# A change to a kernel

A Trainium2 kernel in Tile for eight cores. Each change is traced through the code before it is run; then its result is given, and at the end why.

## The inputs

From the reference program:

~~~python
kernel_name = 'mk_decoder_postln_d1_seqx_r8_92580d'
~~~

The reference program's inputs, by name, type and shape, before any split over the cores:

~~~text
x: bfloat16 [32, 56, 128]
ctx_1024: bfloat16 [32, 1500, 128]
L0_attn_w_qkv: bfloat16 [128, 384]
L0_attn_proj_matrix: bfloat16 [16, 8, 32]
L0_attn_w_out: bfloat16 [128, 128]
L0_attn_b_out: bfloat16 [128]
L0_xattn_Wq: bfloat16 [128, 128]
L0_xattn_bq: bfloat16 [128]
L0_xattn_Wk: bfloat16 [128, 128]
L0_xattn_bk: bfloat16 [128]
L0_xattn_Wv: bfloat16 [128, 128]
L0_xattn_bv: bfloat16 [128]
L0_xattn_Wo: bfloat16 [128, 128]
L0_xattn_bo: bfloat16 [128]
L0_ffn_W1: bfloat16 [128, 512]
L0_ffn_b1: bfloat16 [512]
L0_ffn_quantum_phases: bfloat16 [512]
L0_ffn_quantum_weights_real: bfloat16 [512]
L0_ffn_quantum_weights_imag: bfloat16 [512]
L0_ffn_W2: bfloat16 [512, 128]
L0_ffn_b2: bfloat16 [128]
~~~

## The kernel

This version passes the check below.

~~~python
import contextlib
import numpy as np
import ml_dtypes
import concourse.bass as bass
from concourse import mybir
BF = mybir.dt.bfloat16
F32 = mybir.dt.float32
ACT = mybir.ActivationFunctionType
ALU = mybir.AluOpType
ENG = mybir.EngineType
NQ = 56
NB = 4
KC = 125
NC = 12
EPS = 1e-5
MAGIC = 12582912.0
TWO_PI = float(2.0 * np.pi)
SCALE = float(1.0 / np.sqrt(8.0))
def input_shard_spec():
    core = ("core_a", "core_b", "hbm")
    return {"x": (core, None, None), "ctx_1024": (core, None, None)}
def _constants():
    p = np.arange(128)[:, None]
    ident = np.eye(128)
    kvmask = (p // 32 == (np.arange(32)[None] // 8)).astype(np.float32)
    pmask = (p // 8 == np.arange(16)[None]).astype(np.float32)
    eps = np.float32(1e-8)
    parts = []
    for _ in range(3):
        h = np.float32(ml_dtypes.bfloat16(eps))
        parts.append(h)
        eps = np.float32(eps - h)
    zep = np.zeros((128, 32))
    zep[0:3] = np.array(parts)[:, None]
    return np.concatenate([ident, kvmask, pmask, zep], 1).astype(ml_dtypes.bfloat16)
def kernel(tc, ins, outs):
    nc = tc.nc
    out = outs[0]
    x, ctx = ins["x"], ins["ctx_1024"]
    ca = nc.inline_tensor(_constants(), name="masks")
    with contextlib.ExitStack() as es:
        one = es.enter_context(tc.tile_pool(name="one", bufs=1))
        wk = es.enter_context(tc.tile_pool(name="wk", bufs=3))
        pp = es.enter_context(tc.tile_pool(name="pp", bufs=5))
        ps_o = es.enter_context(tc.tile_pool(name="ps_o", bufs=1, space=bass.MemoryType.PSUM))
        ps_m = es.enter_context(tc.tile_pool(name="ps_m", bufs=3, space=bass.MemoryType.PSUM))
        head = es.enter_context(contextlib.ExitStack())
        ps_h = head.enter_context(tc.tile_pool(name="ps_h", bufs=4, space=bass.MemoryType.PSUM))
        es.enter_context(tc.manual_schedule(engines={ENG.PE, ENG.Activation, ENG.DVE, ENG.Pool, ENG.SP}))
        tiles = []
        def mtile(shape, dtype, tag, name):
            tiles.append(name)
            return ps_m.tile(shape, dtype, tag=tag, name=name)
        def mm(o, l, r, start=True, stop=True, **kw):
            return nc.tensor.matmul(o, l, r, start=start, stop=stop, skip_group_check=True, **kw)
        def mmc(o, l, r, start=True, stop=True):
            m = l.shape[-1]
            for j in range(0, m, 32):
                e = min(j + 32, m)
                mm(o[j:e], l[:, j:e], r, start, stop)
        def vcopy(o, i):
            return nc.vector.tensor_copy(out=o, in_=i)
        def acopy(o, i):
            return nc.scalar.copy(out=o, in_=i)
        def flat(t):
            return t.rearrange("p a b -> p (a b)")
        xt = one.tile([128, 2, 128], BF, name="xt")
        nc.vector.memset(xt[:], 0.0)
        xv = x.rearrange("(a b) n d -> b n a d", b=2)
        csa = one.tile([128, 208], BF, name="csa")
        ident, kvmask, pmask = csa[:, 0:128], csa[:, 128:160], csa[:, 160:176]
        zep = csa[:, 176:208]
        wqkv = one.tile([128, 384], BF, name="wqkv")
        proj = one.tile([128, 32], BF, name="proj")
        wraw = one.tile([128, 4, 128], BF, name="wraw")
        wkraw = wraw[:, 3, :]
        wout = one.tile([128, 128], BF, name="wout")
        w1 = one.tile([128, 512], BF, name="w1")
        w2 = one.tile([128, 4, 128], BF, name="w2")
        rows = one.tile([32, 128], BF, name="rows")
        brow = one.tile([128, 3, 128], BF, name="brow")
        b1row = one.tile([128, 512], BF, name="b1row")
        nc.vector.memset(rows[:], 0.0)
        nc.vector.memset(brow[:], 0.0)
        KEY = [0, 0, 0, 4]
        cT = [one.tile([128, 1504], BF, name=f"cT{b}") for b in range(NB)]
        wT = one.tile([128, 3, 128], BF, name="wT")
        wvT, wqT, woT = (wT[:, i, :] for i in range(3))
        wkh = one.tile([128, 16, 128], BF, name="wkh")
        vv = [one.tile([128, NC, 8, 32], BF, name=f"vv{b}") for b in range(NB)]
        va = [one.tile([128, 4, 64], BF, name=f"va{b}") for b in range(NB)]
        def rows_of(b):
            return slice(64 * (b % 2), 64 * (b % 2) + NQ)
        crows = ctx.rearrange("b k d -> (b k) d")
        def load_ctx(b, lo, hi):
            r = 1500 * b - KEY[b]
            nc.sync.dma_start_transpose(out=cT[b][:, lo:hi], in_=crows[r + lo:r + hi])
        def load_w(e, i, n):
            e.dma_start(out=wraw[:, i, :], in_=ins["L0_xattn_" + n][:, :])
        nc.scalar.preload_act_table_set("natural_log_exp_and_others")
        nc.sync.dma_start(out=csa[:], in_=ca[:, :])
        nc.sync.dma_start(out=xt[0:NQ], in_=xv[0])
        nc.sync.dma_start(out=xt[64:64 + NQ], in_=xv[1])
        nc.gpsimd.dma_start(out=proj[:], in_=ins["L0_attn_proj_matrix"].rearrange("h d f -> (h d) f"))
        nc.sync.dma_start(out=wqkv[:], in_=ins["L0_attn_w_qkv"][:, :])
        load_w(nc.gpsimd, 3, "Wk")
        load_w(nc.gpsimd, 0, "Wv")
        load_w(nc.gpsimd, 1, "Wq")
        nc.gpsimd.dma_start(out=brow[0:1, 0, :], in_=ins["L0_attn_b_out"][None, :])
        nc.gpsimd.dma_start(out=rows[0:1, :], in_=ins["L0_xattn_bq"][None, :])
        load_ctx(0, 0, 752)
        load_ctx(0, 752, 1504)
        nc.sync.dma_start(out=wout[:], in_=ins["L0_attn_w_out"][:, :])
        nc.sync.dma_start(out=rows[1:2, :], in_=ins["L0_xattn_bv"][None, :])
        for i, n in enumerate(("quantum_phases", "quantum_weights_real", "quantum_weights_imag")):
            nc.sync.dma_start(out=rows[4 + 4 * i:8 + 4 * i, :], in_=ins["L0_ffn_" + n].rearrange("(c p) -> c p", p=128))
        load_ctx(1, 0, 1504)
        load_w(nc.sync, 2, "Wo")
        load_ctx(2, 0, 1504)
        load_ctx(3, 0, 1504)
        nc.sync.dma_start(out=brow[0:1, 1, :], in_=ins["L0_xattn_bo"][None, :])
        nc.sync.dma_start(out=brow[0:1, 2, :], in_=ins["L0_ffn_b2"][None, :])
        nc.gpsimd.memset(vv[0][:, :, :, 16:32], 1.0)
        for g in range(4):
            hs = slice(4 * g, 4 * g + 4)
            nc.gpsimd.tensor_tensor(out=wkh[:, hs], in0=wkraw.unsqueeze(1).broadcast_to([128, 4, 128]),
                                    in1=pmask[:, hs].unsqueeze(2).broadcast_to([128, 4, 128]), op=ALU.mult)
        for b in range(1, 4):
            nc.gpsimd.memset(vv[b][:, :, :, 16:32], 1.0)
        for b in (2, 3):
            nc.gpsimd.memset(va[b][:], 0.0)
            nc.gpsimd.memset(va[b][rows_of(b), :, 32:64], 1.0)
        nc.gpsimd.memset(b1row[:], 0.0)
        mhalf = one.tile([128, 1], F32, name="mhalf")
        nc.vector.memset(mhalf[:], -0.5)
        epsc = one.tile([128, 1], F32, name="epsc")
        nc.vector.memset(epsc[:], EPS)
        ones = one.tile([128, 128], BF, name="ones")
        nc.vector.memset(ones[:], 1.0)
        for b in range(2):
            nc.vector.memset(va[b][:], 0.0)
            nc.vector.memset(va[b][rows_of(b), :, 32:64], 1.0)
        x1b = one.tile([128, 2, 128], BF, name="x1b")
        x2b = one.tile([128, 2, 128], BF, name="x2b")
        x2T = one.tile([128, 2, 128], BF, name="x2T")
        frac = one.tile([128, 2, 4, 128], F32, name="frac")
        ob = one.tile([128, 2, 128], BF, name="ob")
        mine = one.tile([128, 2, 128], BF, name="mine")
        last = one.tile([128, 128], BF, name="last")
        got = one.tile([128, 8, 256], BF, name="got")
        gotl = one.tile([128, 8, 128], BF, name="gotl")
        nc.vector.memset(x1b[:], 0.0)
        pbd = one.tile([128, 16, 32], BF, name="pbd")
        vecs = one.tile([128, 32], F32, name="vecs")
        qbd = [one.tile([128, 16, NQ], BF, name=f"qbd{b}") for b in range(NB)]
        def rstd_of(mv, sl, on_act, name):
            rs = wk.tile([128, 1], F32, tag="rs", name="rs" + name)
            if on_act:
                nc.scalar.activation(out=rs[sl], in_=mv[sl, 1:2], func=ACT.Ln, bias=epsc[sl])
                nc.scalar.activation(out=rs[sl], in_=rs[sl], func=ACT.Exp, scale=-0.5)
            else:
                nc.gpsimd.tensor_scalar(out=rs[sl], in0=mv[sl, 1:2], scalar1=EPS, scalar2=None, op0=ALU.add)
                nc.gpsimd.tensor_tensor(out=rs[sl], in0=rs[sl], in1=mhalf[sl], op=ALU.pow)
            return rs
        def stats(r, sl, name):
            st = wk.tile([128, 6], F32, tag="st", name="st" + name)
            mv = wk.tile([128, 2], F32, tag="mv", name="mv" + name)
            nc.vector.bn_stats(out=st[sl], in_=r)
            nc.vector.bn_aggr(out=mv[sl], in_=st[sl])
            return mv
        def normed(o, py, sl, mv, rs):
            nc.vector.tensor_scalar(out=o, in0=py, scalar1=mv[sl, 0:1], scalar2=rs[sl], op0=ALU.subtract, op1=ALU.mult)
        def transpose(o, i, col):
            k, m = i.shape[0], i.shape[-1]
            idn = ident[0:k, 0:k] if k == 128 or i.base_partition() == 0 else ident[64:64 + k, 64:64 + k]
            if not col:
                return nc.tensor.transpose(o, i, idn)
            for j in range(0, m, 32):
                e = min(j + 32, m)
                nc.tensor.transpose(o[j:e], i[:, j:e], idn)
        def query(b, pq2, first, tile, tag):
            qs = wk.tile([128, NQ], BF, tag="qs", name="qs")
            nc.vector.tensor_scalar(out=qs[:], in0=pq2, scalar1=vecs[:, 0:1], scalar2=None, op0=ALU.add)
            if not first:
                yield 70, 200, 0
            for u in range(2):
                pg = tile([128, 8, NQ], F32, tag=tag, name="pg")
                for h in range(8):
                    (mm if first else mmc)(pg[:, h, :], wkh[:, 8 * u + h, :], qs[:])
                (acopy if first and u else vcopy)(qbd[b][:, 8 * u:8 * u + 8], pg[:])
                if not first or u:
                    yield 240, 540, 0
        qf = [one.tile([128, 4, 128], BF, name=f"qf{a}") for a in range(2)]
        kfs = [None, None]
        def features(a, first):
            t_ = (lambda o, i: nc.tensor.transpose(o, i, ident)) if first else (lambda o, i: transpose(o, i, True))
            m_ = mm if first else mmc
            tile, tag = (ps_h.tile, "h") if first else (mtile, "m")
            px = tile([128, 128], BF, tag=tag, name="px")
            t_(px[:], xt[:, a, :])
            xT = wk.tile([128, 128], BF, tag="xT", name="xT")
            vcopy(xT[:], px[:])
            yield 70, 150, 0
            pq = tile([128, 2, 128], F32, tag=tag, name="pq")
            m_(pq[:, 0, :], wqkv[:, 128:256], xT[:])
            m_(pq[:, 1, :], wqkv[:, 0:128], xT[:])
            pv = tile([128, 128], F32, tag=tag, name="pv")
            m_(pv[:], xT[:], wqkv[:, 256:384])
            kqT = wk.tile([128, 2, 128], BF, tag="kqT", name="kqT")
            cp = acopy if first else vcopy
            cp(kqT[:], pq[:])
            for b in (2 * a, 2 * a + 1):
                s = rows_of(b)
                cp(va[b][s, :, 0:32], pv[s].rearrange("p (c j) -> p c j", c=4))
            yield 200, 750, 0
            ke = wk.tile([128, 512], BF, tag="ke", name="ke")
            kr = wk.tile([128, 512], BF, tag="kr", name="kr")
            qe = wk.tile([128, 4, 128], BF, tag="qe", name="qe")
            if first:
                pk = [ps_h.tile([128, 256], F32, tag="h", name="pk") for i in range(2)]
                for i in range(2):
                    mm(pk[i][:], kqT[:, 0, :], flat(pbd[:, 8 * i:8 * i + 8, :]))
            else:
                pk = tile([128, 512], F32, tag=tag, name="pk")
                m_(pk[:], kqT[:, 0, :], flat(pbd[:]))
                nc.scalar.activation(out=ke[:], in_=pk[:], func=ACT.Exp)
                yield 260, 0, 1500
                nc.vector.tensor_scalar(out=ke[:], in0=ke[:], scalar1=1.0, scalar2=None, op0=ALU.min)
                nc.vector.scalar_tensor_tensor(out=kr[:], in0=pk[:], scalar=1.0, in1=ke[:], op0=ALU.add, op1=ALU.max)
            pf = tile([128, 4, 128], F32, tag=tag, name="pf")
            for c in range(4):
                m_(pf[:, c, :], flat(pbd[:, 4 * c:4 * c + 4, :]), kqT[:, 1, :])
            if first:
                for i in range(2):
                    ci, cj = slice(256 * i, 256 * i + 256), slice(256 - 256 * i, 512 - 256 * i)
                    nc.scalar.activation(out=ke[:, ci], in_=pk[i][:], func=ACT.Exp)
                    nc.vector.tensor_scalar(out=kr[:, cj], in0=pk[1 - i][:], scalar1=0.0, scalar2=None, op0=ALU.max)
                nc.vector.tensor_scalar(out=ke[:], in0=ke[:], scalar1=1.0, scalar2=None, op0=ALU.min)
            nc.scalar.activation(out=qe[:], in_=pf[:], func=ACT.Exp)
            kfs[a] = (ke, kr) if first else (kr,)
            yield 270, 950, 600
            nc.vector.tensor_scalar(out=qe[:], in0=qe[:], scalar1=1.0, scalar2=None, op0=ALU.min)
            for w in ((slice(0, 64), slice(64, 128)) if first else (slice(0, 128),)):
                nc.vector.scalar_tensor_tensor(out=qf[a][:, :, w], in0=pf[:, :, w], scalar=1.0, in1=qe[:, :, w],
                                               op0=ALU.add, op1=ALU.max)
                yield 0, 950, 0
        def attend(b, first):
            a, h, sl = b // 2, 64 * (b % 2), rows_of(b)
            w = sl
            tile, tag = (ps_h.tile, "h") if first else (mtile, "m")
            m_ = mm if first else mmc
            pkv = tile([128, 8, 32], F32, tag=tag, name="pkv")
            for c in range(4):
                for i, f in enumerate(kfs[a]):
                    m_(flat(pkv[:, 2 * c:2 * c + 2, :]), f[:, 128 * c:128 * c + 128], va[b][:, c, :],
                       i == 0 and (not first or c == 0), i == len(kfs[a]) - 1)
            km = wk.tile([128, 8, 32], BF, tag="kvm", name="kvm")
            nc.vector.tensor_tensor(out=km[:], in0=pkv[:], in1=kvmask.unsqueeze(1).broadcast_to([128, 8, 32]),
                                    op=ALU.mult)
            yield 140, 340, 0
            pa = tile([128, 2, NQ], F32, tag=tag, name="pa")
            for c in range(4):
                mm(pa[32 * c:32 * c + 32, 1, :], zep, ones[:, 0:NQ], True, False)
            for t in (1, 0):
                for c in range(4):
                    mm(pa[32 * c:32 * c + 32, t, :], km[:, 2 * c + t, :], qf[a][:, c, w], False, True)
            zr = wk.tile([128, NQ], F32, tag="zr", name="zr")
            nc.vector.reciprocal(out=zr[:], in_=pa[:, 1, :])
            aT = wk.tile([128, NQ], BF, tag="aT", name="aT")
            nc.vector.tensor_tensor(out=aT[:], in0=pa[:, 0, :], in1=zr[:], op=ALU.mult)
            if first:
                py = tile([128, 128], F32, tag=tag, name="py")
                m_(py[sl], ones[:, 0:NQ], brow[:, 0, :], True, False)
                m_(py[sl], ident[:, sl], xt[:, a, :], False, False)
            yield 110, 680, 0
            if not first:
                py = tile([128, 128], F32, tag=tag, name="py")
                m_(py[sl], ones[:, 0:NQ], brow[:, 0, :], True, False)
                m_(py[sl], ident[:, sl], xt[:, a, :], False, False)
            m_(py[sl], aT[:], wout[:], False, True)
            mv = stats(py[sl], sl, "a")
            rs = rstd_of(mv, sl, first, "a")
            if not first:
                yield 210, 400, 850
            normed(x1b[sl, a, :], py[sl], sl, mv, rs)
            yield 0, 320, 0
            pt = tile([128, 128], BF, tag=tag, name="pt")
            if first:
                nc.tensor.transpose(pt[:, sl], x1b[sl, a, :], ident[sl, sl])
            else:
                transpose(pt[:], x1b[:, a, :], True)
            x1T = wk.tile([128, NQ], BF, tag="x1T", name="x1T")
            vcopy(x1T[:], pt[:, sl])
            yield 70, 100, 0
            pq2 = tile([128, NQ], F32, tag=tag, name="pq2")
            m_(pq2[:], wqT, x1T[:])
            yield from query(b, pq2[:], first, tile, tag)
        def keys(b, c):
            return cT[b][:, KEY[b] + KC * c:KEY[b] + KC * c + KC]
        def values(b, first):
            for g in range(3):
                p = (ps_h.tile if first else mtile)([128, 4, 128], F32, tag="h" if first else "m", name="pvv")
                for c in range(4):
                    (mm if first else mmc)(p[:KC, c, :], keys(b, 4 * g + c), wvT)
                (acopy if first else vcopy)(vv[b][:KC, 4 * g:4 * g + 4, :, 0:16],
                                            p[:KC].rearrange("k c (g d) -> k c g d", d=16))
                yield 270, 600, 0
        turnb = one.tile([128, 4, NQ], F32, name="turnb")
        def after(b, po, last):
            a, h, sl = b // 2, 64 * (b % 2), rows_of(b)
            col = not last
            oc = wk.tile([128, 4, NQ], BF, tag="oc", name="oc")
            vcopy(flat(oc[:]), po[:])
            yield 0, 350, 0
            pot = mtile([128, 4, 4, 32], BF, tag="m", name="pot")
            for i in range(4):
                transpose(pot[sl, 2 * (i % 2) + i // 2].rearrange("p a b -> p (a b)"), oc[:, i, :], col)
            rec = wk.tile([128, 4, 4], F32, tag="rec", name="rec")
            nc.vector.reciprocal(out=rec[sl], in_=pot[sl, :, :, 16])
            o5 = ob[sl, a, :].rearrange("p (r j s d) -> p r j s d", r=2, j=4, s=2)
            for s in range(2):
                nc.vector.tensor_tensor(out=o5[:, :, :, s, :], in0=pot[sl, 2 * s:2 * s + 2, :, 8 * s:8 * s + 8],
                                        in1=rec[sl, 2 * s:2 * s + 2].unsqueeze(3).broadcast_to([NQ, 2, 4, 8]), op=ALU.mult)
            yield 270, 700, 0
            pt = mtile([128, 128], BF, tag="m", name="pto")
            if last:
                nc.tensor.transpose(pt[:, sl], ob[sl, a, :], ident[sl, sl])
            else:
                transpose(pt[:], ob[:, a, :], True)
            oT = wk.tile([128, NQ], BF, tag="oT", name="oT")
            nc.vector.tensor_scalar(out=oT[:], in0=pt[:, sl], scalar1=vecs[:, 1:2], scalar2=None, op0=ALU.add)
            yield 70, 200, 0
            py = mtile([128, 128], F32, tag="m", name="pyx")
            m_ = mmc if col else mm
            m_(py[sl], ones[:, 0:NQ], brow[:, 1, :], True, False)
            m_(py[sl], ident[:, sl], x1b[:, a, :], False, False)
            m_(py[sl], oT[:], woT, False, True)
            mv = stats(py[sl], sl, "b")
            rs = rstd_of(mv, sl, False, "b")
            yield 210, 400, 850
            normed(x2b[sl, a, :], py[sl], sl, mv, rs)
            yield 0, 320, 0
            pt = mtile([128, 128], BF, tag="m", name="ptx")
            if last:
                nc.tensor.transpose(pt[:, sl], x2b[sl, a, :], ident[sl, sl])
            else:
                transpose(pt[:], x2b[:, a, :], True)
            vcopy(x2T[:, a, sl], pt[:, sl])
            yield 70, 100, 0
            ph = mtile([128, 4, NQ], F32, tag="m", name="ph")
            for c in range(4):
                cs = slice(128 * c, 128 * c + 128)
                m_(ph[:, c, :], b1row[:, cs], ones[:, 0:NQ], True, False)
                m_(ph[:, c, :], w1[:, cs], x2T[:, a, sl], False, True)
            t = wk.tile([128, 4, NQ], F32, tag="t", name="t")
            n = wk.tile([128, 4, NQ], F32, tag="n", name="n")
            e = nc.vector if last else nc.gpsimd
            nc.vector.scalar_tensor_tensor(out=t[:], in0=ph[:], scalar=0.1 / TWO_PI, in1=turnb[:], op0=ALU.mult, op1=ALU.add)
            e.tensor_scalar(out=n[:], in0=t[:], scalar1=MAGIC, scalar2=MAGIC, op0=ALU.add, op1=ALU.subtract)
            e.tensor_tensor(out=frac[:, a, :, sl], in0=t[:], in1=n[:], op=ALU.subtract)
            yield 260, 350, 0
        turn = one.tile([128, 4], F32, name="turn")
        tmp = one.tile([128, 4], F32, name="tmp")
        sc = one.tile([128, 2, 4], F32, name="sc")
        def phases():
            p = nc.gpsimd
            p.tensor_scalar(out=turn[:], in0=vecs[:, 4:8], scalar1=1.0 / TWO_PI, scalar2=None, op0=ALU.mult)
            p.tensor_scalar(out=tmp[:], in0=turn[:], scalar1=MAGIC, scalar2=MAGIC, op0=ALU.add, op1=ALU.subtract)
            p.tensor_tensor(out=sc[:, 0, :], in0=turn[:], in1=tmp[:], op=ALU.subtract)
            p.tensor_scalar(out=sc[:, 1, :], in0=sc[:, 0, :], scalar1=0.25, scalar2=None, op0=ALU.add)
            p.tensor_copy(out=turnb[:], in_=sc[:, 0, :].unsqueeze(2).broadcast_to([128, 4, NQ]))
            p.tensor_scalar(out=tmp[:], in0=sc[:, 1, :], scalar1=MAGIC, scalar2=MAGIC, op0=ALU.add, op1=ALU.subtract)
            p.tensor_tensor(out=sc[:, 1, :], in0=sc[:, 1, :], in1=tmp[:], op=ALU.subtract)
        def load_vecs():
            pv = mtile([128, 32], BF, tag="m", name="pvec")
            nc.tensor.transpose(pv[:], rows[:], ident[0:32, 0:32])
            vcopy(vecs[:], pv[:])
        f0, s0, s1 = features(0, True), attend(0, True), attend(1, False)
        v0 = values(0, True)
        next(f0)
        for i in range(2):
            hs = slice(8 * i, 8 * i + 8)
            nc.vector.tensor_tensor(
                out=pbd[:, hs], in0=proj[:].unsqueeze(1).broadcast_to([128, 8, 32]),
                in1=pmask[:, hs].unsqueeze(2).broadcast_to([128, 8, 32]), op=ALU.mult)
        next(f0)
        next(f0)
        next(f0)
        next(s0)
        next(f0)
        pw = mtile([128, 2, 128], BF, tag="m", name="pw")
        for i in range(2):
            nc.tensor.transpose(pw[:, i, :], wraw[:, i, :], ident)
        acopy(wT[:, 0:2], pw[:])
        next(v0)
        next(s0)
        next(v0)
        load_vecs()
        next(s0)
        next(v0)
        next(s1)
        next(s0)
        next(s0)
        pw = mtile([128, 128], BF, tag="m", name="pwo")
        nc.tensor.transpose(pw[:], wraw[:, 2, :], ident)
        vcopy(woT, pw[:])
        phases()
        head.close()
        main = es.enter_context(contextlib.ExitStack())
        ps_s = main.enter_context(tc.tile_pool(name="ps_s", bufs=2, space=bass.MemoryType.PSUM, reuse_waits="tile"))
        STEP, OWN = 830, 580
        side = []
        clock = {"pe": 0, "dve": 0, "next": 0}
        freed = [0] * 3
        def add(deadline, g, ready=0, first=True):
            side.append([deadline, g, ready, first])
            side.sort(key=lambda e: (not e[3], e[0]))
        def part(e):
            took = len(tiles)
            try:
                p, d, late = next(e[1])
            except StopIteration:
                side.remove(e)
                return
            clock["pe"] += p
            clock["dve"] = max(clock["dve"], clock["pe"] + 250) + d if d else clock["dve"]
            e[2] = max(clock["dve"] if d else 0, clock["pe"] + 250) + 150 + late
            for _ in range(len(tiles) - took):
                freed.append(e[2] + (400 if late else 0))
        def step(i):
            clock["next"] = max(clock["pe"] - 100, clock["next"]) + STEP
            clock["pe"] = max(clock["pe"], clock["next"] - STEP) + OWN
            end = clock["next"]
            while clock["pe"] < end:
                able = [e for e in side if e[2] <= clock["pe"]]
                if not able or freed[-3] > clock["pe"]:
                    break
                part(able[0])
        def finish(deadline):
            while any(e[0] <= deadline for e in side):
                first = min((e for e in side if e[0] <= deadline), key=lambda e: e[2])
                clock["pe"] = max(clock["pe"], first[2])
                part(first)
        def both(f, *gs):
            yield from f
            for d, g in gs:
                add(d, g, clock["dve"])
        nc.gpsimd.dma_start(out=b1row[0:1, :], in_=ins["L0_ffn_b1"][None, :])
        nc.gpsimd.dma_start(out=w1[:], in_=ins["L0_ffn_W1"][:, :])
        nc.gpsimd.dma_start(out=w2[:], in_=ins["L0_ffn_W2"].rearrange("(c p) d -> p c d", p=128))
        def clears():
            for t in (ob, x2b):
                nc.vector.memset(t[:], 0.0)
                yield 0, 150, 0
            for h in (NQ, 64 + NQ):
                nc.vector.memset(x2T[:, :, h:h + 8], 0.0)
                nc.vector.memset(frac[:, :, :, h:h + 8], 0.0)
                yield 0, 200, 0
            for t in (mine, last):
                nc.vector.memset(t[:], 0.0)
                yield 0, 150, 0
        add(12, clears(), 0, False)
        add(12, s1)
        add(11.5, values(1, False), 0, False)
        add(22, both(features(1, False), (24, attend(2, False)), (36, attend(3, False))))
        add(23, values(2, False), 0, False)
        add(35, values(3, False), 0, False)
        pend = []
        cur = [None]
        def flush():
            b, c, pt_ = pend.pop(0)
            if c == 0:
                cur[0] = ps_o.tile([128, 224], F32, tag="o", name=f"po{b}")
            po = cur[0]
            for r in range(2):
                for j in range(4):
                    g = 4 * r + j
                    mm(po[32 * j:32 * j + 32, 112 * r:112 * r + 112], vv[b][:KC, c, g, :], pt_[:KC, 112 * g:112 * g + 112],
                       c == 0 and r == 0, c == NC - 1)
            if c == NC - 1 and b < NB - 1:
                g = after(b, po, False)
                next(g)
                add(12 * b + 36, g, clock["dve"])
        for b in range(NB):
            finish(12 * b)
            for c in range(NC):
                s = ps_s.tile([128, 2, 512], F32, tag="s", name="s")
                pb = pp.tile([128, 896], BF, tag="p", name="p")
                for u in range(2):
                    mmc(s[:KC, u, 0:448], keys(b, c), flat(qbd[b][:, 8 * u:8 * u + 8]))
                nc.scalar.activation(out=pb[:KC].rearrange("p (u k) -> p u k", u=2), in_=s[:KC, :, 0:448],
                                     func=ACT.Exp, scale=SCALE)
                pend.append((b, c, pb))
                if len(pend) > 2:
                    flush()
                step(12 * b + c)
        while pend:
            flush()
        finish(1000)
        main.close()
        cc = es.enter_context(tc.collective(replica_groups=[list(range(8))], shared_outs=[got[:], gotl[:]], sems=2))
        ps_t = es.enter_context(tc.tile_pool(name="ps_t", bufs=4, space=bass.MemoryType.PSUM, reuse_waits="tile"))
        sn = one.tile([128, 2, 4], F32, name="sn")
        av = one.tile([128, 4], F32, name="av")
        dA = one.tile([128, 4, 128], BF, name="dA")
        sb = one.tile([128, 2, 4, 128], BF, name="sb")
        wr, wi = vecs[:, 8:12], vecs[:, 12:16]
        def amplitudes():
            p = nc.gpsimd
            nc.scalar.activation(out=sn[:], in_=sc[:], func=ACT.Sin, scale=TWO_PI)
            p.tensor_tensor(out=av[:], in0=sn[:, 1, :], in1=wr, op=ALU.mult)
            p.tensor_tensor(out=tmp[:], in0=sn[:, 0, :], in1=wi, op=ALU.mult)
            p.tensor_tensor(out=av[:], in0=av[:], in1=tmp[:], op=ALU.add)
            p.tensor_tensor(out=av[:], in0=av[:], in1=wi, op=ALU.mult)
            p.tensor_scalar(out=av[:], in0=av[:], scalar1=0.1, scalar2=None, op0=ALU.mult)
        def sines(a, w):
            nc.scalar.activation(out=sb[:, a, :, w], in_=frac[:, a, :, w], func=ACT.Sin, scale=TWO_PI)
        def ffn(a, w, o):
            n = w.stop - w.start
            pz = ps_t.tile([128, 4, n], F32, tag="t", name="pz")
            for c in range(4):
                cs = slice(128 * c, 128 * c + 128)
                mm(pz[:, c, :], b1row[:, cs], ones[:, 0:n], c == 0, False)
                mm(pz[:, c, :], w1[:, cs], x2T[:, a, w], False, False)
            for c in range(4):
                mm(pz[:, c, :], dA[:, c, :], sb[:, a, c, w], False, True)
            ab = wk.tile([128, 4, 128], BF, tag="ab", name="ab")
            nc.scalar.activation(out=ab[:, :, 0:n], in_=pz[:], func=ACT.Relu)
            yield
            py = mtile([128, 128], F32, tag="m", name="pyf")
            mm(py[w], ones[:, 0:n], brow[:, 2, :], True, False)
            mm(py[w], ident[:, w], x2b[:, a, :], False, False)
            for c in range(4):
                mm(py[w], ab[:, c, 0:n], w2[:, c, :], False, c == 3)
            mv = stats(py[w], w, "c")
            rs = rstd_of(mv, w, False, "c")
            yield
            normed(o, py[w], w, mv, rs)
            yield
        def send(o, i, sem):
            inc = cc.remote_dma_broadcast_einops(o, i, remote_sem=sem, repeat="R p f -> S p R f")
            cc.wait_inc(sem, inc, acquire=[o])
        ov = out.rearrange("(r a b) n d -> b a n r d", a=2, b=2)
        def store(b, i):
            nc.sync.dma_start(out=ov[b % 2, b // 2], in_=i)
        g3 = after(3, cur[0], True)
        f0, f2 = ffn(0, slice(0, 128), mine[:, 0, :]), ffn(1, slice(0, 64), mine[0:64, 1, :])
        f3 = ffn(1, slice(64, 128), last[64:128, :])
        next(g3)
        amplitudes()
        sines(0, slice(0, 128))
        sines(1, slice(0, 64))
        next(g3)
        for c in range(4):
            nc.scalar.activation(out=dA[:, c, :], in_=ident, func=ACT.Copy, scale=av[:, c:c + 1])
        next(g3)
        next(g3)
        next(f0)
        next(f2)
        next(g3)
        next(g3)
        next(g3)
        sines(1, slice(64, 128))
        next(f0)
        next(f2)
        next(f3)
        next(f0)
        next(f2)
        send(got[:], flat(mine[:]), cc.sems[0])
        next(f3)
        for b in range(3):
            store(b, got[rows_of(b), :, 128 * (b // 2):128 * (b // 2) + 128])
        next(f3)
        send(gotl[:], last[:], cc.sems[1])
        store(3, gotl[rows_of(3)])
~~~

## The check

Each version is built for the chip and then run in the instruction-level simulator with its race detector on. The run must end, and the outputs must be finite and agree with the reference within bounds. A version can fail by a data race, a semaphore race, a deadlock, NaN or inf, wrong values, a read of memory that it has not written, or a refusal by the build. The simulator fills memory that was never written with NaN and refuses most reads of bytes that still belong to an earlier tile. Tile gives a tile its slot at its first write; tiles of one tag take their slots in the order in which the code first writes them, while other ready work may be reordered; a deadlock over slots is found when the kernel is built.

## Change 1, to the kernel above

~~~diff
--- before.py
+++ after.py
@@ -84,9 +84,11 @@
         nc.vector.memset(brow[:], 0.0)
         KEY = [0, 0, 0, 4]
         cT = [one.tile([128, 1504], BF, name=f"cT{b}") for b in range(NB)]
-        wT = one.tile([128, 3, 128], BF, name="wT")
-        wvT, wqT, woT = (wT[:, i, :] for i in range(3))
+        wT = one.tile([128, 2, 128], BF, name="wT")
+        wvT, woT = (wT[:, i, :] for i in range(2))
         wkh = one.tile([128, 16, 128], BF, name="wkh")
+        wqk = one.tile([128, 16, 128], BF, name="wqk")
+        bqb = one.tile([128, NQ], BF, name="bqb")
         vv = [one.tile([128, NC, 8, 32], BF, name=f"vv{b}") for b in range(NB)]
         va = [one.tile([128, 4, 64], BF, name=f"va{b}") for b in range(NB)]
         def rows_of(b):
@@ -120,12 +122,11 @@
         load_ctx(3, 0, 1504)
         nc.sync.dma_start(out=brow[0:1, 1, :], in_=ins["L0_xattn_bo"][None, :])
         nc.sync.dma_start(out=brow[0:1, 2, :], in_=ins["L0_ffn_b2"][None, :])
-        nc.gpsimd.memset(vv[0][:, :, :, 16:32], 1.0)
         for g in range(4):
             hs = slice(4 * g, 4 * g + 4)
             nc.gpsimd.tensor_tensor(out=wkh[:, hs], in0=wkraw.unsqueeze(1).broadcast_to([128, 4, 128]),
                                     in1=pmask[:, hs].unsqueeze(2).broadcast_to([128, 4, 128]), op=ALU.mult)
-        for b in range(1, 4):
+        for b in range(4):
             nc.gpsimd.memset(vv[b][:, :, :, 16:32], 1.0)
         for b in (2, 3):
             nc.gpsimd.memset(va[b][:], 0.0)
@@ -178,18 +179,24 @@
             for j in range(0, m, 32):
                 e = min(j + 32, m)
                 nc.tensor.transpose(o[j:e], i[:, j:e], idn)
-        def query(b, pq2, first, tile, tag):
-            qs = wk.tile([128, NQ], BF, tag="qs", name="qs")
-            nc.vector.tensor_scalar(out=qs[:], in0=pq2, scalar1=vecs[:, 0:1], scalar2=None, op0=ALU.add)
-            if not first:
-                yield 70, 200, 0
+        def query(b, first, tile, tag):
+            m_ = mm if first else mmc
+            pg = []
+            def bias(u):
+                pg.append(tile([128, 8, NQ], F32, tag=tag, name="pg"))
+                for h in range(8):
+                    m_(pg[u][:, h, :], wkh[:, 8 * u + h, :], bqb[:], h == 0, False)
+            if first:
+                bias(0)
+                bias(1)
+            x1T = yield
             for u in range(2):
-                pg = tile([128, 8, NQ], F32, tag=tag, name="pg")
+                if not first:
+                    bias(u)
                 for h in range(8):
-                    (mm if first else mmc)(pg[:, h, :], wkh[:, 8 * u + h, :], qs[:])
-                (acopy if first and u else vcopy)(qbd[b][:, 8 * u:8 * u + 8], pg[:])
-                if not first or u:
-                    yield 240, 540, 0
+                    m_(pg[u][:, h, :], wqk[:, 8 * u + h, :], x1T, False, True)
+                (acopy if first and u else vcopy)(qbd[b][:, 8 * u:8 * u + 8], pg[u][:])
+                yield
         qf = [one.tile([128, 4, 128], BF, name=f"qf{a}") for a in range(2)]
         kfs = [None, None]
         def features(a, first):
@@ -284,6 +291,8 @@
                 yield 210, 400, 850
             normed(x1b[sl, a, :], py[sl], sl, mv, rs)
             yield 0, 320, 0
+            q = query(b, first, tile, tag)
+            next(q)
             pt = tile([128, 128], BF, tag=tag, name="pt")
             if first:
                 nc.tensor.transpose(pt[:, sl], x1b[sl, a, :], ident[sl, sl])
@@ -292,9 +301,11 @@
             x1T = wk.tile([128, NQ], BF, tag="x1T", name="x1T")
             vcopy(x1T[:], pt[:, sl])
             yield 70, 100, 0
-            pq2 = tile([128, NQ], F32, tag=tag, name="pq2")
-            m_(pq2[:], wqT, x1T[:])
-            yield from query(b, pq2[:], first, tile, tag)
+            q.send(x1T[:])
+            if not first:
+                yield 460, 540, 0
+            next(q)
+            yield 460, 540, 0
         def keys(b, c):
             return cT[b][:, KEY[b] + KC * c:KEY[b] + KC * c + KC]
         def values(b, first):
@@ -375,32 +386,50 @@
             pv = mtile([128, 32], BF, tag="m", name="pvec")
             nc.tensor.transpose(pv[:], rows[:], ident[0:32, 0:32])
             vcopy(vecs[:], pv[:])
+        WARM = [20, 0, 0, 0, 0]
+        junk = ps_o.tile([128, 224], F32, tag="o", name="junk")
+        def warm(n):
+            for _ in range(n):
+                mm(junk[:, 0:64], ones[:], ones[:, 0:64])
+        def products(g):
+            p = ps_h.tile([128, 4, 128], F32, tag="h", name="pqk")
+            mm(flat(p[:]), wraw[:, 1, :], flat(wkh[:, 4 * g:4 * g + 4]))
+            acopy(wqk[:, 4 * g:4 * g + 4], p[:])
         f0, s0, s1 = features(0, True), attend(0, True), attend(1, False)
         v0 = values(0, True)
+        warm(WARM[0])
         next(f0)
         for i in range(2):
             hs = slice(8 * i, 8 * i + 8)
             nc.vector.tensor_tensor(
                 out=pbd[:, hs], in0=proj[:].unsqueeze(1).broadcast_to([128, 8, 32]),
                 in1=pmask[:, hs].unsqueeze(2).broadcast_to([128, 8, 32]), op=ALU.mult)
-        next(f0)
-        next(f0)
+        warm(WARM[1])
+        next(f0)
+        warm(WARM[2])
+        next(f0)
+        warm(WARM[3])
+        pw = mtile([128, 128], BF, tag="m", name="pw")
+        nc.tensor.transpose(pw[:], wraw[:, 0, :], ident)
         next(f0)
         next(s0)
         next(f0)
-        pw = mtile([128, 2, 128], BF, tag="m", name="pw")
-        for i in range(2):
-            nc.tensor.transpose(pw[:, i, :], wraw[:, i, :], ident)
-        acopy(wT[:, 0:2], pw[:])
-        next(v0)
+        acopy(wvT, pw[:])
+        warm(WARM[4])
         next(s0)
+        products(0)
+        products(1)
         next(v0)
         load_vecs()
+        vcopy(bqb[:], vecs[:, 0:1].broadcast_to([128, NQ]))
         next(s0)
+        products(2)
+        products(3)
         next(v0)
         next(s1)
         next(s0)
         next(s0)
+        next(v0)
         pw = mtile([128, 128], BF, tag="m", name="pwo")
         nc.tensor.transpose(pw[:], wraw[:, 2, :], ident)
         vcopy(woT, pw[:])
~~~

### Trace

1. The hunks in order.
   - `wT` shrinks to `[128, 2, 128]`, with `wvT` and `woT` as its two halves. `wqT` goes. `wqk` `[128,16,128]` and `bqb` `[128,56]` are added.
   - The `vv[0]` ones memset on Pool moves behind the four `wkh` products.
   - `query` becomes a generator that receives `x1T` by `send`. It has a bias matmul pass and a data pass into one `pg` bank, and tag `qs` goes.
   - `attend` creates `q` after `normed`, primes it before `pt`, then sends and steps it. `pq2` goes.
   - `warm`, `junk` (tag "o") and `products` (tag "h") are added.
   - The head order changes: the `pw` transpose is earlier, `wvT` is copied alone, `bqb` is filled after `load_vecs`, and the third `next(v0)` is later.

2. `wT` indices. `load_w` fills `wraw` index 0 with Wv, 1 with Wq, 2 with Wo and 3 with Wk. `nc.tensor.transpose(pw[:], wraw[:, 0, :], ident)` then `acopy(wvT, pw[:])` fills half 0, and `vcopy(woT, pw[:])` from index 2 fills half 1. The only `wqT` use was `m_(pq2[:], wqT, ...)`, which is removed. No stale name remains.

3. `vv[0]` memset. It writes columns 16:32, while `values` writes 0:16. The first reader is `flush`, after the head, and Tile tracks the Pool write. Only Pool order moves.

4. Algebra of `wqk`. Before, q = Wq·x1 (`wqT` as lhsT), and pg_h = wkh_hᵀ(q + bq). Now `mm(flat(p[:]), wraw[:, 1, :], flat(wkh[:, 4g:4g+4]))` gives Wqᵀ·wkh, since matmul is lhsT.T @ rhs. As lhsT, `wqk_h` yields wkh_hᵀ·Wq·x1, which is the data term. The bias pass yields wkh_hᵀ·bq in all 56 columns. The sum equals the old value, with bf16 rounding moved from `qs` to `wqk`. The rounding is of the same size.

5. Who writes `bqb` and when? `load_vecs()` transposes `rows`, whose row 0 is bq, into `vecs[:, 0]`. `vcopy(bqb[:], vecs[:, 0:1].broadcast_to([128, NQ]))` follows on DVE with F32 in and bf16 out in SBUF, which is legal there. The first reader is `bias(0)` in s0's fourth step, emitted after `products(3)`. bq arrived as bf16, so nothing is lost. It is written first.

6. Who writes `wqk`? `products(0..3)` cover heads 0–15 in groups of four. Each output is 4×128 fp32 = 2048 B, exactly one bank, and ScalarE copies PSUM to SBUF. All four are emitted before the first `q.send`. Operands `wraw[:, 1]` and `wkh` come from Pool's queue, and Tile supplies the waits.

7. Accumulation flags. `pg` is 8×56×4 = 1792 B, one bank. In the bias pass `h == 0` alone has start. The Trainium skill's PSUM page says first_mm clears the bits of the whole bank over the quadrants written, and a write without it overwrites where the bit is clear. First path, h=0: a 128-row output clears all four quadrants. h=1, 4, 7 find clear bits and overwrite. The data pass has start False and adds on every head. Non-first path: `mmc` issues j=0,32,64,96 with start True at h=0, clearing each quadrant once before that quadrant's h=1. No later start touches the bank before the copy, so sums hold.

8. Generator protocol. `next(q)` runs to `x1T = yield`. `q.send(x1T[:])` runs u=0 and returns at the bottom yield, and `next(q)` runs u=1 and returns at the next. No StopIteration escapes. `pg` appends in order 0, 1, so `pg[u]` exists. In the first path both biases are appended at priming. s0 has five yields: km, 110, 320, 70, 460. The head calls `next(s0)` five times. v0 gets three calls for three groups, and f0 five.

9. Does tag "h" with four slots jam? The write order is px, pq, pv, pk, pk, pf, pkv, pa, py, pqk0, pqk1, pvv0, pqk2, pqk3, pvv1, pg0, pg1, pt, pvv2. pqk0 and pqk1 need earlier tiles freed: pf is last read by the fifth `next(f0)`, emitted before them, and pkv by km. py stays live over pqk0, pqk1 and pvv0. Besides it, pa, pqk0 and pqk1 are released by copies already emitted, so pvv0 has a slot. py is released by `normed` in s0's third step, ahead of pqk2. pg0 and pg1 are held while pt is written. The other two slots held pqk3 or pvv1, copied on ACT already. No reader of a needed slot is queued behind its waiter.

10. Tag "m", three slots. In the head: pw is read by `acopy(wvT...)`, then pvec, s1's pkv and pwo; each reader is emitted soon after. In the main part `pg` for later batches is allocated, filled and copied within one step, so it is never held across a yield. Does the new cost 460 shift the side order into a jam? Running `step` by hand: step 0 takes s1's pa, px and one pvv. Step 2 takes s1's py (held) and pq, pv. Step 5 takes `normed` and pk (held). Step 6 takes pt and pvv. Step 9 takes s1's pg0 while pk is still held; pt and pvv are already evacuated, so two slots are free.

11. Later holds in "m". features(1) holds one tile at a time; attend 2, attend 3 and `after` hold one py each. Three held at once would block a fourth. `freed[-3] > clock["pe"]` stops new work until the oldest of three is due, and then the holders, where ready, go ahead of `values` and `clears`. In `finish(12)` only s1, values and clears run, with at most one features tile outside. No trip was found with all three slots held and a writer ahead of every release.

12. `junk`. `ps_o` has one slot, and `junk[:, 0:64]` is written by 20 matmuls from `ones`, which DVE memset earlier. All WARM entries but the first are 0. No one reads it. po0 takes the slot after PE's last junk write, on the same engine, and its own start at `c == 0 and r == 0` clears the bits in each quadrant. PSUM banks: 1 + 3 + 4 = 8, unchanged.

13. Lifetimes. `x1T` of tag "x1T" has three buffers and is read in u=1 after one yield. s1 finishes by step 12; attends 2 and 3 then use the rest. `ps_s` reuses the closed `ps_h` banks; its predecessors' last readers, among them the `qbd` copies and pvv2's copy, are emitted before and ordered by Tile. SBUF grows by about 4 KiB per partition, far from the limit.

14. Weighing. No certain fault stands. The riskiest new access is the split accumulation into `pg` with one start per bank; step 7 closes it through `h == 0` and the bank-wide clear. The remaining doubt is slot order in tag "m" under the altered timing. The forecast is a pass.

Verdict before the run: it passes the check (chance of passing: 85 in 100).

### Result

The version passed the check.

## Why change 1 passed

A near version deadlocked:

~~~text
concourse.bass_interp.DeadlockException: Deadlock detected!
Tile pg_1419 (needed by I-1420, InstMatmult from kernel.py::55) is waiting for a slot of tag 'm' of pool 'ps_m' (bufs=3); all of that tag's slots are held by pg_1386, py_1291, pyx_1238.
If the tiles on a line above must be live at the same time, raise bufs= for their tag or give some of them another tag.
Core 0, ins I-1421, InstMatmult from kernel.py::55 deadlocked waiting for instruction I-1420, InstMatmult from kernel.py::55 to start in instruction I-1421
Core 0, ins I-1422, InstMatmult from kernel.py::55 deadlocked waiting for instruction I-1420, InstMatmult from kernel.py::55 to start in instruction I-1422
[cut]
~~~

From that version to this one:

~~~diff
--- before.py
+++ after.py
@@ -183,10 +183,15 @@
             m_ = mm if first else mmc
             pg = []
-            for u in range(2):
+            def bias(u):
                 pg.append(tile([128, 8, NQ], F32, tag=tag, name="pg"))
                 for h in range(8):
                     m_(pg[u][:, h, :], wkh[:, 8 * u + h, :], bqb[:], h == 0, False)
+            if first:
+                bias(0)
+                bias(1)
             x1T = yield
             for u in range(2):
+                if not first:
+                    bias(u)
                 for h in range(8):
                     m_(pg[u][:, h, :], wqk[:, 8 * u + h, :], x1T, False, True)
@@ -288,6 +293,5 @@
             yield 0, 320, 0
             q = query(b, first, tile, tag)
-            if first:
-                next(q)
+            next(q)
             pt = tile([128, 128], BF, tag=tag, name="pt")
             if first:
@@ -298,12 +302,9 @@
             vcopy(x1T[:], pt[:, sl])
             yield 70, 100, 0
-            if not first:
-                next(q)
-                yield 460, 0, 0
             q.send(x1T[:])
             if not first:
-                yield 230, 540, 0
+                yield 460, 540, 0
             next(q)
-            yield 230, 540, 0
+            yield 460, 540, 0
         def keys(b, c):
             return cT[b][:, KEY[b] + KC * c:KEY[b] + KC * c + KC]
~~~

The riskiest place is tag "m", which has three slots. For a later batch, `query` runs while parked generators still hold tiles: `after` keeps its `pyx` and `attend` its `py` over `yield 210, 400, 850`, with `normed` still to be written.

The near version's `for u in range(2):` loop ran both bias passes for such a batch before any data matmul. Its message shows this: pg_1386 is held, pg_1419 wants a slot, and the 33-id gap fits one tile plus 8 × 4 = 32 matmuls. The other holders are py_1291 and pyx_1238, likely another batch's `attend` and an `after`. pg_1386 is freed only by its `qbd` copy, after data matmuls that stand behind pg_1419's bias on PE. Two `pg` plus two parked tiles need four slots.

In this version `if not first:` / `bias(u)` sits inside the second loop, next to the data matmuls and the `qbd` copy. One `pg` lives at a time and is drained before a yield, so even beside `pyx` and `py` three slots suffice. `bias(0)` and `bias(1)` go ahead together only under `if first:`, in the four-slot tag "h". The message names the holders; that a slot is freed only after the last access to its tile is Tile's rule, which neither the message nor the check spells out.

The sums hold because only `h == 0` starts the bank, by the Trainium skill's PSUM page.

The trace in hindsight. The forecast was right. Step 10 decided it: "`pg` for later batches is allocated, filled and copied within one step" is the property that the near version lacked. Steps 7 and 8 rightly close the accumulation flags and the generator calls. Recounted, the trips of step 10 hold: step 0 takes `pa`, `px` and one `pvv`, and step 9 takes s1's `pg` while `pk` is held. Step 11 left the later trips partly unrun ("No trip was found"), and leaned on `freed[-3]`, which is a prediction that `finish` does not consult. The pass settles that doubt about tag "m" for the build. It settles nothing about the chip.

To carry over. When a change splits an accumulation into an early and a late pass, count how many PSUM tiles of the tag stay live together, including those that other interleaved generators hold across a yield, and check that the tag has a slot for each; where it has not, drain each new tile before the next of its tag is written.
